# A change to a kernel

A Trainium2 kernel in raw Bass. Each change is traced through the code before it is run; then its result is given, and at the end why.

## The inputs

The reference program's inputs, by name, type and shape:

~~~text
L0_attn_x: float32 [1, 1024, 256]
L0_attn_w_qkv: float32 [256, 768]
L0_attn_w_out: float32 [256, 256]
L0_attn_decay_param: float32 [16]
L0_ffn_router_w: float32 [8, 256]
L0_ffn_w_gate_up: float32 [8, 256, 1024]
L0_ffn_w_down: float32 [8, 512, 256]
L0_ffn_shared_gate_up: float32 [256, 1024]
L0_ffn_shared_down: float32 [512, 256]
~~~

## The kernel

This version passes the check below. Parts that the changes do not touch are left out, as marked.

~~~python
from contextlib import ExitStack
import concourse.bass as bass
from concourse import mybir
ALU = mybir.AluOpType
ACT = mybir.ActivationFunctionType
AX = mybir.AxisListType
F32 = mybir.dt.float32
F32R = mybir.dt.float32r
BF16 = mybir.dt.bfloat16
I32 = mybir.dt.int32
P = 128
HEADS = 16
EPS_LN = 1e-5
EPS_DEN = 1e-6
SLOTS = 144
HS = SLOTS // 2
WARM = 14
def build(nc, x, w_qkv, w_out, decay_param, router_w, w_gate_up, w_down, shared_gate_up, shared_down, out):
    _, T, D = x.shape
    E, _, F2 = w_gate_up.shape
    F = F2 // 2
    NT = T // P
    KC = D // P
    FC = F // P
    NH = T // 512
    TH = NT // NH
    HC = HEADS // KC
    HD = D // HEADS
    TILES = (T + E * (SLOTS - 1)) // SLOTS
    STEPS = (T - 1) // SLOTS
    ROWS = (TILES + 2) * SLOTS
    x_rows = x.rearrange("a (i p) d -> p (a i) d", p=P)
    out_rows = out.rearrange("a (i p) d -> p (a i) d", p=P)
    sorted_rows = nc.dram_tensor("sorted_rows", (ROWS, D), F32, kind="Internal").ap()
    rden_rows = nc.dram_tensor("rden_rows", (NT * D, P), F32, kind="Internal").ap()
    with ExitStack() as ctx:
        def sb(name, shape, dt):
            return ctx.enter_context(nc.sbuf_tensor(name, shape, dt))
        def sem(name):
            return ctx.enter_context(nc.semaphore(name))
        ident = sb("ident", [P, P], F32)
        before = sb("before", [P, P], BF16)
        ones = sb("ones", [P, P], BF16)
        nothing = sb("nothing", [P, P], BF16)
# ... lines 45 to 47 left out
        spread = sb("spread", [HEADS, KC, P], F32)
# ... lines 49 to 54 left out
        ZK = 16
        ZW = ROWS * D // P // ZK
        zeros = sb("zeros", [P, ZW], F32)
        x_sb = sb("x_sb", [P, NT, D], F32)
        xn = sb("xn", [P, NT, D], F32)
        bn = sb("bn", [P, NT, 6], F32)
        mv = sb("mv", [P, NT, 2], F32)
# ... lines 62 to 65 left out
        rstd = sb("rstd", [P, NT], F32)
        shift = sb("shift", [P, NT], F32)
        xT_hi = sb("xT_hi", [P, KC, T], F32R)
        xT_lo = sb("xT_lo", [P, KC, T], F32R)
        router = sb("router", [E, D], F32)
        rT = sb("rT", [P, KC, 2, E], F32R)
# ... lines 72 to 89 left out
        wqkv = sb("wqkv", [P, KC, 3 * D], F32)
        wqkv_hi = sb("wqkv_hi", [P, KC, 3 * D], F32R)
        wqkv_lo = sb("wqkv_lo", [P, KC, 3 * D], F32R)
# ... lines 93 to 96 left out
        dec_h = sb("dec_h", [HEADS, 1], F32)
        decay = sb("decay", [P, KC], F32)
# ... lines 99 to 120 left out
        early = wqkv[:, :, :].rearrange("p c n -> p (c n)")
        xg = early[0:HS, 0:2 * D].rearrange("p (j d) -> p j d", j=2)
        xgT = k_sb[:, 0:KC * SLOTS].rearrange("p (c s) -> p c s", c=KC)
        hr = early[:, 2 * D:2 * D + FC * SLOTS].rearrange("p (f s) -> p f s", f=FC)
        lrow = early[0:2 * E, 0:T].rearrange("p (n t) -> p n t", n=NH)
        second_hi = wqkv_hi[:, :, :].rearrange("p c n -> p (c n)")
        second_lo = wqkv_lo[:, :, :].rearrange("p c n -> p (c n)")
        sdn_hi = second_hi[:, 0:FC * D].rearrange("p (f d) -> p f d", f=FC)
# ... lines 129 to 136 left out
        ps = ctx.enter_context(nc.psum_tensor("ps", [P, 8, 512], F32))
        ROUTE = 6
        logit_ps = ps[:, 7, 0:NT * 2 * E].rearrange("p (i h e) -> p e i h", h=2, e=E)
        rank_ps = ps[:, ROUTE, 128:128 + NT * E]
        count_ps = ps[:, ROUTE, 192:192 + NT * E]
        s_x = [sem(f"s_x{n}") for n in range(2 * NH)]
        s_router = sem("s_router")
        s_dec = sem("s_dec")
        s_wqkv = sem("s_wqkv")
        s_wout = sem("s_wout")
        s_sgu = sem("s_sgu")
        s_sdn = sem("s_sdn")
# ... lines 149 to 154 left out
        s_rstd = sem("s_rstd")
        s_xn = sem("s_xn")
        s_xna = sem("s_xna")
        s_xT = sem("s_xT")
        s_rT = sem("s_rT")
        s_rhi = sem("s_rhi")
        s_rlo = sem("s_rlo")
        s_xhi = sem("s_xhi")
        s_xlo = sem("s_xlo")
        s_lrow = sem("s_lrow")
        s_lcopy = sem("s_lcopy")
        s_logit = sem("s_logit")
        s_top = sem("s_top")
        s_gexp = sem("s_gexp")
# ... lines 169 to 171 left out
        s_plan = sem("s_plan")
        s_xs = sem("s_xs")
        s_scatter = sem("s_scatter")
        s_whk = sem("s_whk")
        s_whi = sem("s_whi")
        s_wlo = sem("s_wlo")
        s_dece = sem("s_dece")
        s_dech = sem("s_dech")
        s_decp = sem("s_decp")
        s_qkv = sem("s_qkv")
        s_er = sem("s_er")
        s_kv = sem("s_kv")
        s_q = sem("s_q")
# ... lines 185 to 223 left out
        s_dve = sem("s_dve")
# ... lines 225 to 227 left out
        gate_bank = [4, 0, 2, 4] + [2, 0, 4, 2]
        def three(o, w_hi, w_lo, m_hi, m_lo, start, stop):
            nc.tensor.matmul(o, w_hi, m_hi, start=start, stop=False)
            nc.tensor.matmul(o, w_hi, m_lo, start=False, stop=False)
            return nc.tensor.matmul(o, w_lo, m_hi, start=False, stop=stop)
        @block.sync
        def _(sp):
            for n in range(2 * NH):
                two = slice(2 * n, 2 * n + 2)
                sp.dma_start(x_sb[:, two, :], x_rows[:, two, :]).then_inc(s_x[n], 16)
            sp.dma_start(router[:, :], router_w).then_inc(s_router, 16)
            sp.dma_start(dec_in[:, :], decay_param.rearrange("(h o) -> h o", o=1)).then_inc(s_dec, 16)
            sp.dma_start(wqkv[:, :, :], w_qkv.rearrange("(c p) n -> p c n", p=P)).then_inc(s_wqkv, 16)
            sp.wait_ge(s_wqkv, 16)
            sp.dma_start(sgu[:, :, :], shared_gate_up.rearrange("(c p) n -> p c n", p=P)).then_inc(s_sgu, 16)
            sp.wait_ge(s_const, 1)
            sp.dma_start(sorted_rows.rearrange("r d -> (r d)").rearrange("(p k w) -> p k w", p=P, k=ZK),
                         zeros[:, :].unsqueeze(1).broadcast_to([P, ZK, ZW])).then_inc(s_zero, 16)
            sp.dma_start(sdn[:, :, :], shared_down.rearrange("(c p) n -> p c n", p=P)).then_inc(s_sdn, 16)
            sp.dma_start(wout[:, :, :], w_out.rearrange("(c p) n -> p c n", p=P)).then_inc(s_wout, 16)
            for e in range(2):
                sp.dma_start(gu[e][:, :, :], gu_dram[e]).then_inc(s_gu[e], 16)
                sp.dma_start(dn[e][:, :, :], dn_dram[e]).then_inc(s_dn[e], 16)
            def refill(i, p):
                done = sp.value_load(plan[0:1, bass.ds(2 * i + p, 1)], min_val=1, max_val=TILES)
                sp.wait_ge(s_gup, 2 * done)
                sp.dma_start(gu[p][:, :, :], gu_dram[bass.ds(2 * i + (p + 2), 1)].rearrange("e p c n -> p (e c) n")).then_inc(s_gu[p], 16)
                sp.wait_ge(s_down, done)
                sp.dma_start(dn[p][:, :, :], dn_dram[bass.ds(2 * i + (p + 2), 1)].rearrange("e p c n -> p (e c) n")).then_inc(s_dn[p], 16)
            sp.wait_ge(s_scatter, 16 * NT)
            sp.wait_ge(s_wlo, 3)
            sp.dma_start(xg, sorted_rows[SLOTS:2 * SLOTS, :].rearrange("(j p) d -> p j d", p=HS)).then_inc(s_xg0, 16)
            sp.wait_ge(s_rdTc, 1)
            sp.dma_start(rden_rows.rearrange("(q d) t -> q d t", d=HD), rdT[:, :].unsqueeze(1).broadcast_to([NT * HEADS, HD, P])).then_inc(s_rdram, 16)
            sp.wait_ge(s_plan, 1)
            with sp.Fori(0, E // 2 - 1) as i:
                for p in range(2):
                    refill(i, p)
            sp.wait_ge(s_rdram, 16)
            for c in range(KC):
                sp.dma_start(rspread[:, c, :].rearrange("p (i t) -> p i t", i=NT),
                             rden_rows.rearrange("(i c p) t -> c p i t", c=KC, p=P)[c]).then_inc(s_spread, 16)
            for i in range(NT):
                sp.wait_ge(s_fin, i + 1)
                sp.dma_start(out_rows[:, i, :], x_sb[:, i, :]).then_inc(s_out, 16)
            sp.wait_ge(s_out, 16 * NT)
        @block.gpsimd
        def _(pool):
            pool.memset(eps[:, :], EPS_LN)
            pool.memset(zeros[:, :], 0.0).then_inc(s_const, 1)
            pool.memset(ident[:, :], 0.0).then_inc(s_const, 1)
            pool.memset(ones[:, :], 1.0).then_inc(s_const, 1)
            pool.memset(nothing[:, :], 0.0)
            pool.memset(head_of[:, :], 1.0).then_inc(s_const, 1)
            pool.memset(spread[:, :, :], 1.0).then_inc(s_const, 1)
            pool.wait_ge(s_const, 5)
            pool.affine_select(out=ident[:, :], in_=ident[:, :], compare_op=ALU.not_equal, fill=1.0,
# ... lines 285 to 305 left out
            pool.tensor_copy(em[:, :], em_int[:, :]).then_inc(s_const, 1)
            pool.tensor_copy(steps[:, :, 1:], steps_int[:, :, 1:]).then_inc(s_const, 1)
            pool.memset(steps[:, :, 0:1], -1.0).then_inc(s_const, 1)
            for k, j in enumerate((1, 2, 0)):
                if k == 0:
                    pool.wait_ge(s_whk, 1)
                else:
                    pool.wait_ge(s_whi, k)
                cols = slice(j * D, (j + 1) * D)
                pool.tensor_tensor(wqkv_lo[:, :, cols], wqkv[:, :, cols], wqkv_hi[:, :, cols].bitcast(F32), ALU.subtract).then_inc(s_wlo, 1)
            def sgu_low(c):
                for h in range(2):
                    pool.wait_ge(s_shi, 2 * c + (h + 1))
                    cols = slice(h * F, (h + 1) * F)
                    pool.tensor_tensor(sgu_lo[:, c, cols], sgu[:, c, cols], sgu_hi[:, c, cols].bitcast(F32), ALU.subtract).then_inc(s_slo, 1)
            sgu_low(0)
            pool.wait_ge(s_zero, 16)
# ... lines 323 to 327 left out
            pool.wait_ge(s_qmin, 1)
            pool.tensor_tensor(q_sb[:, c, n * 512:(n + 1) * 512], ez[:, 1, :], rz[:, 1, :], ALU.add).then_inc(s_q, 1)
            sgu_low(1)
            pool.wait_ge(s_slot, 1)
            for i in range(NT):
                pool.wait_ge(s_xs, i + 1)
                pool.indirect_dma_start(sorted_rows, bass.IndirectOffsetOnAxis(ap=slot_row[:, i:i + 1], axis=0),
                                        xn[:, i, :], None).then_inc(s_scatter, 16)
            pool.wait_ge(s_q, 2 * NH)
            for c in range(KC):
                pool.tensor_tensor(kvsum[:, c, :], q_sb[:, c, :], kvsum[:, c, :], ALU.mult).then_inc(s_qkv_sum, 1)
            pool.wait_ge(s_plan, 1)
            total = pool.value_load(plan[0:1, E - 1:E], min_val=E, max_val=TILES)
# ... lines 341 to 347 left out
            pool.wait_ge(s_phi, 2)
            pool.tensor_tensor(wout_lo, wout[:, :, :], wout_hi.bitcast(F32), ALU.subtract).then_inc(s_plo, 1)
            pool.wait_ge(s_ystore, 16 * total + 32)
            pool.sem_inc(s_stored, 1)
# ... lines 352 to 358 left out
        @block.scalar
        def _(act):
            A = nc.scalar.activation
            def norm(n):
                act.wait_ge(s_rstd, n + 1)
                for i in (n * TH + 2, n * TH + 3):
                    A(xn[:, i, :], x_sb[:, i, :], ACT.Identity, scale=rstd[:, i:i + 1], bias=shift[:, i:i + 1]).then_inc(s_xna, 1)
            def x_hi(n):
                act.wait_ge(s_xT, TH * (n + 1))
                for c in range(KC):
                    A(xT_hi[:, c, n * 512:(n + 1) * 512], ps[:, 4 + c, :], ACT.Copy).then_inc(s_xhi, 1)
            act.wait_ge(s_const, 1)
            A(root_eps[:, :], eps[:, :], ACT.Sqrt)
            act.wait_ge(s_var, 1)
            A(sd[:, 0:TH], mv[:, 0:TH, 1], ACT.Sqrt, bias=eps[:, 0:1]).then_inc(s_sd, 1)
            norm(0)
            act.wait_ge(s_rT, 1)
            A(rT[:, :, 0, :], ps[:, 7, 0:KC * E].rearrange("p (c e) -> p c e", e=E), ACT.Copy).then_inc(s_rhi, 1)
            x_hi(0)
            act.wait_ge(s_wqkv, 16)
            for j in (2, 0):
                A(wqkv_hi[:, :, j * D:(j + 1) * D], wqkv[:, :, j * D:(j + 1) * D], ACT.Copy).then_inc(s_whi, 1)
            act.wait_ge(s_var, 2)
            A(sd[:, TH:NT], mv[:, TH:NT, 1], ACT.Sqrt, bias=eps[:, 0:1]).then_inc(s_sd, 1)
            norm(1)
            act.wait_ge(s_dec, 16)
            A(dec_e[:, :], dec_in[:, :], ACT.Exp, scale=-1.0).then_inc(s_dece, 1)
            def scale_tokens(tiles):
                act.wait_ge(s_xT, NT)
                act.wait_ge(s_slot, 1)
                for i in tiles:
                    A(xn[:, i, :], xn[:, i, :], ACT.Identity, scale=gate[:, i:i + 1]).then_inc(s_xs, 1)
            for a in range(2 * NH):
                if a == 2:
                    act.wait_ge(s_top, 1)
                    A(gexp[:, :], top[:, :], ACT.Exp, scale=-1.0).then_inc(s_gexp, 1)
                for j, t in ((0, 3 * a), (1, 3 * a + 2)):
                    act.wait_ge(s_qkv, t + 1)
                    if a >= 1:
                        act.wait_ge((s_kv, s_q)[j], a)
                    A(ez[:, j, :], ps[:, t % 4, :], ACT.Exp)
                    A(rz[:, j, :], ps[:, t % 4, :], ACT.Relu).then_inc(s_er, 1)
                    if t == 0:
                        x_hi(1)
                    if t == 3:
                        act.wait_ge(s_wlo, 3)
                        act.wait_ge(s_lrow, NH)
                        A(lrow[:, 1, :], ps[0:2 * E, ROUTE, :], ACT.Copy).then_inc(s_lcopy, 1)
                    if t in (8, 9):
                        scale_tokens({8: range(0, 3), 9: range(3, NT)}[t])
                if a < KC:
                    act.wait_ge(s_sgu, 16)
                    for h in range(2):
                        A(sgu_hi[:, a, h * F:(h + 1) * F], sgu[:, a, h * F:(h + 1) * F], ACT.Copy).then_inc(s_shi, 1)
            def sorted_copy(done, bank):
                act.wait_ge(s_xgT, done)
                A(xgT, ps[:, bank, 0:KC * SLOTS].rearrange("p (c s) -> p c s", c=KC), ACT.Copy).then_inc(s_xgc, 1)
            def shared_silu(n):
                for f in range(FC + 1):
# ... lines 418 to 423 left out
                    if n == 0 and f == FC - 1:
                        act.wait_ge(s_sdn, 16)
                        A(sdn_hi, sdn[:, :, :], ACT.Copy).then_inc(s_phi, 1)
                        act.wait_ge(s_wout, 16)
                        A(wout_hi, wout[:, :, :], ACT.Copy).then_inc(s_phi, 1)
                    if n == 1 and f < KC:
                        act.wait_ge(s_att, f + 1)
                        A(att_hi[:, f, :], kvsum[:, f, :], ACT.Copy).then_inc(s_atth, 1)
                    if n == 0 and f == FC:
                        sorted_copy(1, 7)
                        act.wait_ge(s_rdT, 1)
                        A(rdT[:, :], ps[:, ROUTE, 0:P], ACT.Copy).then_inc(s_rdTc, 1)
                    if f >= 1:
                        act.wait_ge(s_sh, k)
                        A(hT_hi[n][:, f - 1, :], h_sb[:, (k - 1) % 2, :], ACT.Copy).then_inc(s_shh, 1)
            act.wait_ge(s_wlo, 3)
            shared_silu(0)
            act.wait_ge(s_q, 2 * NH)
            act.wait_ge(s_plan, 1)
            total = act.value_load(plan[0:1, E - 1:E], min_val=E, max_val=TILES)
            with act.Fori(0, total) as t:
# ... lines 445 to 448 left out
                act.wait_ge(s_down, t + 1)
                A(yT[:, :, :], ps[:, 5:7, 0:SLOTS], ACT.Copy).then_inc(s_yT, 1)
            shared_silu(1)
        @block.vector
        def _(dve):
            steps_done = [0]
            def mark(ins):
                steps_done[0] += 1
                ins.then_inc(s_dve, 1)
                return steps_done[0]
            def need(step):
                dve.wait_ge(s_dve, step)
            def link(ins):
                need(mark(ins))
            V = nc.vector
            def statistics(i):
                if i % 2 == 0:
                    dve.wait_ge(s_x[i // 2], 16)
                return V.bn_stats(bn[:, i, :], x_sb[:, i, :])
            def variances(n):
                for i in range(n * TH, (n + 1) * TH):
                    ins = V.bn_aggr(mv[:, i, :], bn[:, i, :])
                ins.then_inc(s_var, 1)
                dve.wait_ge(s_var, n + 1)
                h = slice(n * TH, (n + 1) * TH)
                V.tensor_scalar(ve[:, h], mv[:, h, 1], EPS_LN, None, ALU.add)
            def normalise(n):
                h = slice(n * TH, (n + 1) * TH)
                dve.wait_ge(s_sd, n + 1)
                link(V.reciprocal(rs[:, h], sd[:, h]))
                link(V.scalar_tensor_tensor(rt[:, h], rs[:, h], -0.5, rs[:, h], ALU.mult, ALU.mult))
                link(V.tensor_tensor(rt[:, h], rt[:, h], ve[:, h], ALU.mult))
                link(V.scalar_tensor_tensor(rstd[:, h], rt[:, h], 1.5, rs[:, h], ALU.add, ALU.mult))
                V.scalar_tensor_tensor(shift[:, h], mv[:, h, 0], -1.0, rstd[:, h], ALU.mult, ALU.mult).then_inc(s_rstd, 1)
                for i in (n * TH, n * TH + 1):
                    V.tensor_scalar(xn[:, i, :], x_sb[:, i, :], mv[:, i, 0:1], rstd[:, i:i + 1], ALU.subtract, ALU.mult).then_inc(s_xn, 1)
            def x_lo(n):
                cols = slice(n * 512, (n + 1) * 512)
                for c in range(KC):
                    dve.wait_ge(s_xhi, 2 * n + c + 1)
                    V.tensor_tensor(xT_lo[:, c, cols], ps[:, 4 + c, :], xT_hi[:, c, cols].bitcast(F32), ALU.subtract).then_inc(s_xlo, 1)
            em_b = em[:, :].unsqueeze(2).broadcast_to([P, E, NT])
            flat = "p e i -> p (e i)"
            def choose():
                dve.wait_ge(s_logit, 1)
                link(V.tensor_reduce(logits[:, :, :], logit_ps, AX.X, ALU.add))
                V.tensor_reduce(top[:, :], logits[:, :, :].rearrange("p e i -> p i e"), AX.X, ALU.max).then_inc(s_top, 1)
                dve.wait_ge(s_top, 1)
                link(V.tensor_tensor(is_top[:, :, :], logits[:, :, :], top[:, :].unsqueeze(1).broadcast_to([P, E, NT]), ALU.is_equal))
                dve.wait_ge(s_const, 19)
                link(V.tensor_tensor(cand[:, :, :], is_top[:, :, :], em_b, ALU.mult))
                link(V.tensor_reduce(first[:, :], cand[:, :, :].rearrange("p e i -> p i e"), AX.X, ALU.min))
                V.tensor_tensor(chosen[:, :, :], em_b, first[:, :].unsqueeze(1).broadcast_to([P, E, NT]), ALU.is_equal).then_inc(s_chosen, 1)
            def place():
                dve.wait_ge(s_rank, 1)
# ... lines 504 to 524 left out
            link(ins)
            variances(0)
            normalise(0)
            dve.wait_ge(s_wqkv, 16)
            V.tensor_copy(wqkv_hi[:, :, D:2 * D], wqkv[:, :, D:2 * D]).then_inc(s_whk, 1)
            dve.wait_ge(s_rhi, 1)
            V.tensor_tensor(rT[:, :, 1, :], ps[:, 7, 0:KC * E].rearrange("p (c e) -> p c e", e=E),
                            rT[:, :, 0, :].bitcast(F32), ALU.subtract).then_inc(s_rlo, 1)
            statistics(TH)
            statistics(TH + 1)
            x_lo(0)
            statistics(TH + 2)
            link(statistics(TH + 3))
            variances(1)
            normalise(1)
            dve.wait_ge(s_wlo, 3)
            dve.wait_ge(s_lrow, 1)
            V.tensor_copy(lrow[:, 0, :], ps[0:2 * E, ROUTE, :]).then_inc(s_lcopy, 1)
            dve.wait_ge(s_dece, 1)
            link(V.tensor_scalar(dec_1[:, :], dec_e[:, :], 1.0, None, ALU.add))
            V.reciprocal(dec_h[:, :], dec_1[:, :]).then_inc(s_dech, 1)
            for a in range(2 * NH):
                n, c = a // 2, a % 2
# ... lines 548 to 550 left out
                link(V.scalar_tensor_tensor(k_sb[:, :], ez[:, 0, :], 1.0, rz[:, 0, :], ALU.min, ALU.add))
                dve.wait_ge(s_qkv, 3 * a + 2)
                V.tensor_tensor(kv_sb[:, :], k_sb[:, :], ps[:, (3 * a + 1) % 4, :], ALU.mult).then_inc(s_kv, 1)
                if a == 0:
                    x_lo(1)
                    dve.wait_ge(s_decp, 1)
                    link(V.tensor_copy(decay[:, :], ps[:, 7, 64:64 + KC]))
                if a == 1:
                    choose()
                V.tensor_tensor_scan(ksum[:, c, cols], rate, k_sb[:, :], ksum[:, c, n * 512 - 1:n * 512] if n else 0.0, ALU.mult, ALU.add)
# ... lines 561 to 564 left out
                if a != 1:
                    dve.wait_ge(s_er, 2 * a + 2)
                    V.scalar_tensor_tensor(q_sb[:, c, cols], ez[:, 1, :], 1.0, rz[:, 1, :], ALU.min, ALU.add).then_inc(s_q, 1)
            def q_ksum(c, n):
                cols = slice(n * 512, (n + 1) * 512)
                V.tensor_tensor(ksum[:, c, cols], q_sb[:, c, cols], ksum[:, c, cols], ALU.mult).then_inc(s_qk, 1)
            def shared_hidden(n, f):
                k = n * FC + f
                if f < FC:
                    dve.wait_ge(s_ss, k + 1)
                    dve.wait_ge(s_sg, 2 * k + 2)
                    if k >= 2:
                        dve.wait_ge(s_shl, k - 1)
                    V.tensor_tensor(h_sb[:, k % 2, :], silu_sb[n][:, k % 2, :], ps[:, gate_bank[k] + 1, :], ALU.mult).then_inc(s_sh, 1)
                if f >= 1:
                    dve.wait_ge(s_shh, k)
                    V.tensor_tensor(hT_lo[n][:, f - 1, :], h_sb[:, (k - 1) % 2, :], hT_hi[n][:, f - 1, :].bitcast(F32), ALU.subtract).then_inc(s_shl, 1)
            dve.wait_ge(s_slo, 4)
            dve.wait_ge(s_q, 2 * NH)
            for c in range(KC):
                q_ksum(c, 0)
# ... lines 586 to 595 left out
            dve.wait_ge(s_phi, 2)
            V.tensor_tensor(sdn_lo, sdn[:, :, :], sdn_hi.bitcast(F32), ALU.subtract).then_inc(s_plo, 1)
            def rows_copy(t):
                dve.wait_ge(s_yback, t + 1)
                dve.wait_ge(s_ystore, 16 * t + 16)
                V.tensor_copy(yrow[:, :, :].rearrange("p j d -> p (j d)"), ps[0:HS, 7, :]).then_inc(s_yrow, 1)
            dve.wait_ge(s_plan, 1)
            total = dve.value_load(plan[0:1, E - 1:E], min_val=E, max_val=TILES)
            with dve.Fori(0, total) as t:
                for h in range(2):
                    dve.wait_ge(s_silu, 2 * t + (h + 1))
                    V.tensor_tensor(hr[:, 2 * h:2 * h + 2, :].rearrange("p f s -> p (f s)"), act_sb[:, h, 0:2 * SLOTS],
                                    ps[:, 2 * h + 1, 0:2 * SLOTS], ALU.mult).then_inc(s_hr, 1)
                    if h == 0:
                        rows_copy(t)
# ... lines 611 to 613 left out
            for c in range(KC):
                V.tensor_tensor(kvsum[:, c, :], kvsum[:, c, :], rspread[:, c, :], ALU.mult).then_inc(s_att, 1)
            for f in range(FC + 1):
                shared_hidden(1, f)
                if f < KC:
                    dve.wait_ge(s_atth, f + 1)
                    V.tensor_tensor(att_lo[:, f, :], kvsum[:, f, :], att_hi[:, f, :].bitcast(F32), ALU.subtract).then_inc(s_attl, 1)
            for i in range(TH):
                dve.wait_ge(s_acc, i + 1)
                V.tensor_tensor(x_sb[:, i, :], x_sb[:, i, :], ps[:, 4 + i, 0:D], ALU.add).then_inc(s_sum, 1)
            dve.wait_ge(s_gather, 16 * NT)
            for i in range(NT):
                if i < TH:
                    dve.wait_ge(s_sum, i + 1)
                V.tensor_tensor(x_sb[:, i, :], x_sb[:, i, :], y_tok[:, i, :], ALU.add).then_inc(s_fin if i < TH else s_sum, 1)
            for i in range(TH, NT):
                dve.wait_ge(s_acc, i + 1)
                dve.wait_ge(s_sum, i + 1)
                V.tensor_tensor(x_sb[:, i, :], x_sb[:, i, :], ps[:, 4 + i % TH, 0:D], ALU.add).then_inc(s_fin, 1)
        @block.tensor
        def _(pe):
            mm = nc.tensor.matmul
            tr = nc.tensor.transpose
            def transpose_tokens(n):
                for j in range(TH):
                    i = n * TH + j
                    if j < 2:
                        pe.wait_ge(s_xn, 2 * n + j + 1)
                    else:
                        pe.wait_ge(s_xna, 2 * n + j - 1)
                    if n and j == 0:
                        pe.wait_ge(s_xlo, 2)
                    for c in range(KC):
                        ins = tr(ps[:, 4 + c, j * P:(j + 1) * P], xn[:, i, c * P:(c + 1) * P], ident[:, :])
                    ins.then_inc(s_xT, 1)
            def router_logits(n):
                pe.wait_ge(s_rlo, 1)
                pe.wait_ge(s_xlo, 2 * n + 2)
                if n:
                    pe.wait_ge(s_lcopy, 1)
                cols = slice(n * 512, (n + 1) * 512)
                both = ps[0:2 * E, ROUTE, :]
                mm(both, rT[:, 0, :, :].rearrange("p h e -> p (h e)"), xT_hi[:, 0, cols], start=True, stop=False)
                for c in range(KC):
                    mm(both[0:E, :], rT[:, c, 0, :], xT_lo[:, c, cols], start=False, stop=False, skip_group_check=True)
                mm(both, rT[:, 1, :, :].rearrange("p h e -> p (h e)"), xT_hi[:, 1, cols], start=False, stop=True).then_inc(s_lrow, 1)
            def transpose_logits():
                pe.wait_ge(s_q, 1)
                pe.wait_ge(s_lcopy, NH)
                for i in range(NT):
                    n, j = i // TH, i % TH
                    ins = tr(ps[:, 7, i * 2 * E:(i + 1) * 2 * E], lrow[:, n, j * P:(j + 1) * P], ident[0:2 * E, 0:2 * E])
                ins.then_inc(s_logit, 1)
            def ranks():
                pe.wait_ge(s_chosen, 1)
                pick = chosen[:, :, :].rearrange("p e i -> p (e i)")
                mm(rank_ps, before[:, :], pick, start=True, stop=True)
                mm(count_ps, ones[:, :], pick, start=True, stop=True).then_inc(s_rank, 1)
            def qkv_tile(t):
                a, j = t // 3, (1, 2, 0)[t % 3]
                n, c = a // 2, a % 2
                if t == 0:
                    pe.wait_ge(s_whk, 1)
                else:
                    if t < 3:
                        pe.wait_ge(s_whi, t)
                    pe.wait_ge(s_xlo, 2 * n + 2)
                if t >= 4:
                    u = t - 4
                    if u % 3 == 1:
                        pe.wait_ge(s_kv, u // 3 + 1)
                    else:
                        pe.wait_ge(s_er, 2 * (u // 3) + (1 if u % 3 == 0 else 2))
                rows = slice(n * 512, (n + 1) * 512)
                cols = slice(j * D + c * P, j * D + (c + 1) * P)
                o = ps[:, t % 4, :]
                def hi_hi():
                    for kc in range(KC):
                        if t == 0:
                            pe.wait_ge(s_xhi, kc + 1)
                        mm(o, wqkv_hi[:, kc, cols], xT_hi[:, kc, rows], start=(kc == 0), stop=False)
                def hi_lo(last):
                    for kc in range(KC):
                        if t == 0:
                            pe.wait_ge(s_xlo, kc + 1)
                        ins = mm(o, wqkv_hi[:, kc, cols], xT_lo[:, kc, rows], start=False, stop=last and kc == KC - 1)
                    return ins
                def lo_hi(last):
                    if t < 3:
                        pe.wait_ge(s_wlo, t + 1)
                    for kc in range(KC):
                        ins = mm(o, wqkv_lo[:, kc, cols], xT_hi[:, kc, rows], start=False, stop=last and kc == KC - 1)
                    return ins
                hi_hi()
                if t == 0:
                    lo_hi(False)
                    ins = hi_lo(True)
                else:
                    hi_lo(False)
                    ins = lo_hi(True)
                ins.then_inc(s_qkv, 1)
            def shared_tile(n, f, u, total=None):
                k = n * FC + f
                if k == 0:
                    pe.wait_ge(s_slo, 3 + u)
                if k == 1 and u == 0:
                    pe.wait_ge(s_er, 4 * NH - 1)
                if k == 2 and u == 0:
                    pe.wait_ge(s_er, 4 * NH)
                    pe.wait_ge(s_kv, 2 * NH)
                if f == 3:
                    pe.wait_ge((s_ss, s_sh)[u], k - 2)
                if k == 6 and u == 0:
                    pe.wait_ge(s_xgc, total + 1)
                    pe.wait_ge(s_yT, total + 1)
                for kc in range(KC):
                    if (k, u, kc) == (FC - 1, 1, 1):
                        transpose_sorted(7, s_xg0, 16)
                    col = u * F + f * P
                    ins = three(ps[:, gate_bank[k] + u, :], sgu_hi[:, kc, col:col + P], sgu_lo[:, kc, col:col + P],
                                xT_hi[:, kc, n * 512:(n + 1) * 512], xT_lo[:, kc, n * 512:(n + 1) * 512], kc == 0, kc == KC - 1)
                ins.then_inc(s_sg, 1)
            def denominators(tiles):
                pe.wait_ge(s_qk, KC * (max(tiles) // TH + 1))
                for i in tiles:
                    for c in range(KC):
                        col = i * HEADS + c * HC
                        ins = mm(ps[:, ROUTE, col:col + HC], ksum[:, c, i * P:(i + 1) * P], head_of[:, :], start=True, stop=True)
                return ins
            def transpose_sorted(bank, s_load, loaded):
                pe.wait_ge(s_load, loaded)
                for c in range(KC):
                    for j in range(2):
                        col = c * SLOTS + j * HS
                        ins = tr(ps[:, bank, col:col + HS], xg[:, j, c * P:(c + 1) * P], ident[0:HS, 0:HS])
                ins.then_inc(s_xgT, 1)
            def transpose_back(copied):
                pe.wait_ge(s_yT, copied)
                for c in range(KC):
                    for j in range(2):
                        ins = tr(ps[0:HS, 7, j * D + c * P:j * D + (c + 1) * P], yT[:, c, j * HS:(j + 1) * HS], ident[:, :])
                ins.then_inc(s_yback, 1)
            pe.wait_ge(s_const, 3)
            with pe.Fori(0, WARM) as _i:
                mm(ps[:, 0, :], ones[:, :], ones[:, :].unsqueeze(1).broadcast_to([P, 4, P]), start=True, stop=True)
            pe.wait_ge(s_const, 11)
            pe.wait_ge(s_router, 16)
            for c in range(KC):
                ins = tr(ps[:, 7, c * E:(c + 1) * E], router[:, c * P:(c + 1) * P], ident[0:E, 0:E])
            ins.then_inc(s_rT, 1)
            transpose_tokens(0)
            for t in range(3):
                qkv_tile(t)
            router_logits(0)
            qkv_tile(3)
            transpose_tokens(1)
            pe.wait_ge(s_dech, 1)
            for c in range(KC):
                ins = mm(ps[:, 7, 64 + c:65 + c], spread[:, c, :], dec_h[:, :], start=True, stop=True)
            ins.then_inc(s_decp, 1)
            qkv_tile(4)
            qkv_tile(5)
            router_logits(1)
            qkv_tile(6)
            transpose_logits()
            qkv_tile(7)
            qkv_tile(8)
            ranks()
            for t in range(9, 11):
                qkv_tile(t)
            ends = []
            def read_end():
                e = len(ends)
                ends.append(pe.value_load(plan[0:1, e:e + 1], min_val=e + 1, max_val=TILES))
# ... lines 788 to 799 left out
            pe.wait_ge(s_rden, 1)
            tr(ps[:, ROUTE, 0:P], rden[:, :], ident[:, :]).then_inc(s_rdT, 1)
            pe.wait_ge(s_sh, FC - 1)
            for e in range(E):
# ... lines 804 to 838 left out
            def finish(n):
                for i in range(n * TH, (n + 1) * TH):
                    j = i % TH
                    if n:
                        pe.wait_ge(s_sum, i - TH + 1)
                    rows = slice(j * P, (j + 1) * P)
                    o = ps[:, 4 + j, 0:D]
# ... lines 846 to 860 left out
_INS = ['L0_attn_x', 'L0_attn_w_qkv', 'L0_attn_w_out', 'L0_attn_decay_param', 'L0_ffn_router_w', 'L0_ffn_w_gate_up',
        'L0_ffn_w_down', 'L0_ffn_shared_gate_up', 'L0_ffn_shared_down']
_OUTS = [((1, 1024, 256), 'float32')]
def kernel(**inputs):
# ... lines 865 to 870 left out
    for name in _INS:
        a = _np.ascontiguousarray(inputs[name])
        arrays[f"in_{name}_dram"] = a
        args.append(nc.dram_tensor(f"in_{name}_dram", a.shape, _mybir.dt.from_np(a.dtype), kind="ExternalInput").ap())
    for i, (shape, dtype) in enumerate(_OUTS):
        dt = _mybir.dt.from_np(_np.dtype(dtype))
        args.append(nc.dram_tensor(f"out_{i}_dram", shape, dt, kind="ExternalOutput").ap())
# ... lines 878 to 881 left out
~~~

## The check

Each version is built for the chip and then run in the instruction-level simulator with its race detector on. The run must end, and the outputs must be finite and agree with the reference within bounds. A version can fail by a data race, a semaphore race, a deadlock, NaN or inf, wrong values, a read of memory that it has not written, or a refusal by the build. The simulator fills memory that was never written with NaN and refuses most reads of bytes that still belong to an earlier tile. The race detector takes semaphore waits and drains, with what follows from them, as order. Queue order serves between TensorE's matmuls and transposes, except in the row-tile case below; on another engine it does not order a compute instruction's write after an earlier compute instruction's read, whatever the distance. It also counts as data races, when nothing orders them, two engines on one PSUM bank and 32-partition quadrant, reads included; two matmuls from different row tiles of one tiling mode into one bank and quadrant; and two Pool instructions in which different Q7 cores both read or both write the same 16 partitions, the cores being counted from each operand's start partition. A wait on an engine's compute instruction covers its earlier compute instructions. Most reads of SBUF or PSUM bytes last written under another tensor's name are refused, padding included.

## Change 1, to the kernel above

~~~diff
--- before.py
+++ after.py
@@ -122,7 +122,6 @@
         xg = early[0:HS, 0:2 * D].rearrange("p (j d) -> p j d", j=2)
         xgT = k_sb[:, 0:KC * SLOTS].rearrange("p (c s) -> p c s", c=KC)
         hr = early[:, 2 * D:2 * D + FC * SLOTS].rearrange("p (f s) -> p f s", f=FC)
-        lrow = early[0:2 * E, 0:T].rearrange("p (n t) -> p n t", n=NH)
         second_hi = wqkv_hi[:, :, :].rearrange("p c n -> p (c n)")
         second_lo = wqkv_lo[:, :, :].rearrange("p c n -> p (c n)")
         sdn_hi = second_hi[:, 0:FC * D].rearrange("p (f d) -> p f d", f=FC)
@@ -137,12 +136,14 @@
         ps = ctx.enter_context(nc.psum_tensor("ps", [P, 8, 512], F32))
         ROUTE = 6
         logit_ps = ps[:, 7, 0:NT * 2 * E].rearrange("p (i h e) -> p e i h", h=2, e=E)
+        rT_ps = ps[:, 7, 256:256 + KC * E].rearrange("p (c e) -> p c e", e=E)
+        decay_ps = ps[:, 7, 320:320 + KC]
         rank_ps = ps[:, ROUTE, 128:128 + NT * E]
         count_ps = ps[:, ROUTE, 192:192 + NT * E]
         s_x = [sem(f"s_x{n}") for n in range(2 * NH)]
         s_router = sem("s_router")
         s_dec = sem("s_dec")
-        s_wqkv = sem("s_wqkv")
+        s_wqkv = [sem(f"s_wqkv{j}") for j in range(3)]
         s_wout = sem("s_wout")
         s_sgu = sem("s_sgu")
         s_sdn = sem("s_sdn")
@@ -155,14 +156,13 @@
         s_rstd = sem("s_rstd")
         s_xn = sem("s_xn")
         s_xna = sem("s_xna")
+        s_xnp = sem("s_xnp")
         s_xT = sem("s_xT")
         s_rT = sem("s_rT")
         s_rhi = sem("s_rhi")
         s_rlo = sem("s_rlo")
-        s_xhi = sem("s_xhi")
+        s_xhi = [sem(f"s_xhi{c}") for c in range(KC)]
         s_xlo = sem("s_xlo")
-        s_lrow = sem("s_lrow")
-        s_lcopy = sem("s_lcopy")
         s_logit = sem("s_logit")
         s_top = sem("s_top")
         s_gexp = sem("s_gexp")
@@ -172,7 +172,6 @@
         s_plan = sem("s_plan")
         s_xs = sem("s_xs")
         s_scatter = sem("s_scatter")
-        s_whk = sem("s_whk")
         s_whi = sem("s_whi")
         s_wlo = sem("s_wlo")
         s_dece = sem("s_dece")
@@ -237,8 +236,7 @@
                 sp.dma_start(x_sb[:, two, :], x_rows[:, two, :]).then_inc(s_x[n], 16)
             sp.dma_start(router[:, :], router_w).then_inc(s_router, 16)
             sp.dma_start(dec_in[:, :], decay_param.rearrange("(h o) -> h o", o=1)).then_inc(s_dec, 16)
-            sp.dma_start(wqkv[:, :, :], w_qkv.rearrange("(c p) n -> p c n", p=P)).then_inc(s_wqkv, 16)
-            sp.wait_ge(s_wqkv, 16)
+            sp.wait_ge(s_wqkv[2], 16)
             sp.dma_start(sgu[:, :, :], shared_gate_up.rearrange("(c p) n -> p c n", p=P)).then_inc(s_sgu, 16)
             sp.wait_ge(s_const, 1)
             sp.dma_start(sorted_rows.rearrange("r d -> (r d)").rearrange("(p k w) -> p k w", p=P, k=ZK),
@@ -306,13 +304,22 @@
             pool.tensor_copy(em[:, :], em_int[:, :]).then_inc(s_const, 1)
             pool.tensor_copy(steps[:, :, 1:], steps_int[:, :, 1:]).then_inc(s_const, 1)
             pool.memset(steps[:, :, 0:1], -1.0).then_inc(s_const, 1)
-            for k, j in enumerate((1, 2, 0)):
-                if k == 0:
-                    pool.wait_ge(s_whk, 1)
-                else:
-                    pool.wait_ge(s_whi, k)
+            def w_hi(j):
                 cols = slice(j * D, (j + 1) * D)
+                pool.wait_ge(s_wqkv[j], 16)
+                pool.tensor_copy(wqkv_hi[:, :, cols], wqkv[:, :, cols]).then_inc(s_whi, 1)
+            def w_lo(k, j):
+                cols = slice(j * D, (j + 1) * D)
+                pool.wait_ge(s_whi, k)
                 pool.tensor_tensor(wqkv_lo[:, :, cols], wqkv[:, :, cols], wqkv_hi[:, :, cols].bitcast(F32), ALU.subtract).then_inc(s_wlo, 1)
+            w_hi(1)
+            pool.wait_ge(s_rstd, 1)
+            pool.tensor_scalar(xn[:, TH - 1, :], x_sb[:, TH - 1, :], mv[:, TH - 1, 0:1], rstd[:, TH - 1:TH], ALU.subtract, ALU.mult).then_inc(s_xnp, 1)
+            w_lo(1, 1)
+            w_hi(2)
+            w_lo(2, 2)
+            w_hi(0)
+            w_lo(3, 0)
             def sgu_low(c):
                 for h in range(2):
                     pool.wait_ge(s_shi, 2 * c + (h + 1))
@@ -359,28 +366,27 @@
         @block.scalar
         def _(act):
             A = nc.scalar.activation
-            def norm(n):
-                act.wait_ge(s_rstd, n + 1)
-                for i in (n * TH + 2, n * TH + 3):
-                    A(xn[:, i, :], x_sb[:, i, :], ACT.Identity, scale=rstd[:, i:i + 1], bias=shift[:, i:i + 1]).then_inc(s_xna, 1)
             def x_hi(n):
                 act.wait_ge(s_xT, TH * (n + 1))
-                for c in range(KC):
-                    A(xT_hi[:, c, n * 512:(n + 1) * 512], ps[:, 4 + c, :], ACT.Copy).then_inc(s_xhi, 1)
+                A(xT_hi[:, 0, n * 512:(n + 1) * 512], ps[:, 4, :], ACT.Copy).then_inc(s_xhi[0], 1)
+            w_qkv_p = w_qkv.rearrange("(c p) n -> p c n", p=P)
+            for j in (1, 2, 0):
+                cols = slice(j * D, (j + 1) * D)
+                act.dma_start(wqkv[:, :, cols], w_qkv_p[:, :, cols]).then_inc(s_wqkv[j], 16)
             act.wait_ge(s_const, 1)
             A(root_eps[:, :], eps[:, :], ACT.Sqrt)
             act.wait_ge(s_var, 1)
             A(sd[:, 0:TH], mv[:, 0:TH, 1], ACT.Sqrt, bias=eps[:, 0:1]).then_inc(s_sd, 1)
-            norm(0)
+            act.wait_ge(s_rstd, 1)
+            A(xn[:, 2, :], x_sb[:, 2, :], ACT.Identity, scale=rstd[:, 2:3], bias=shift[:, 2:3]).then_inc(s_xna, 1)
             act.wait_ge(s_rT, 1)
-            A(rT[:, :, 0, :], ps[:, 7, 0:KC * E].rearrange("p (c e) -> p c e", e=E), ACT.Copy).then_inc(s_rhi, 1)
+            A(rT[:, :, 0, :], rT_ps, ACT.Copy).then_inc(s_rhi, 1)
             x_hi(0)
-            act.wait_ge(s_wqkv, 16)
-            for j in (2, 0):
-                A(wqkv_hi[:, :, j * D:(j + 1) * D], wqkv[:, :, j * D:(j + 1) * D], ACT.Copy).then_inc(s_whi, 1)
             act.wait_ge(s_var, 2)
             A(sd[:, TH:NT], mv[:, TH:NT, 1], ACT.Sqrt, bias=eps[:, 0:1]).then_inc(s_sd, 1)
-            norm(1)
+            act.wait_ge(s_rstd, 2)
+            for i in (TH + 2, TH + 3):
+                A(xn[:, i, :], x_sb[:, i, :], ACT.Identity, scale=rstd[:, i:i + 1], bias=shift[:, i:i + 1]).then_inc(s_xna, 1)
             act.wait_ge(s_dec, 16)
             A(dec_e[:, :], dec_in[:, :], ACT.Exp, scale=-1.0).then_inc(s_dece, 1)
             def scale_tokens(tiles):
@@ -400,10 +406,6 @@
                     A(rz[:, j, :], ps[:, t % 4, :], ACT.Relu).then_inc(s_er, 1)
                     if t == 0:
                         x_hi(1)
-                    if t == 3:
-                        act.wait_ge(s_wlo, 3)
-                        act.wait_ge(s_lrow, NH)
-                        A(lrow[:, 1, :], ps[0:2 * E, ROUTE, :], ACT.Copy).then_inc(s_lcopy, 1)
                     if t in (8, 9):
                         scale_tokens({8: range(0, 3), 9: range(3, NT)}[t])
                 if a < KC:
@@ -482,11 +484,13 @@
                 V.scalar_tensor_tensor(shift[:, h], mv[:, h, 0], -1.0, rstd[:, h], ALU.mult, ALU.mult).then_inc(s_rstd, 1)
                 for i in (n * TH, n * TH + 1):
                     V.tensor_scalar(xn[:, i, :], x_sb[:, i, :], mv[:, i, 0:1], rstd[:, i:i + 1], ALU.subtract, ALU.mult).then_inc(s_xn, 1)
-            def x_lo(n):
+            def x_hi(n):
+                dve.wait_ge(s_xT, TH * (n + 1))
+                V.tensor_copy(xT_hi[:, 1, n * 512:(n + 1) * 512], ps[:, 5, :]).then_inc(s_xhi[1], 1)
+            def x_lo(n, c):
                 cols = slice(n * 512, (n + 1) * 512)
-                for c in range(KC):
-                    dve.wait_ge(s_xhi, 2 * n + c + 1)
-                    V.tensor_tensor(xT_lo[:, c, cols], ps[:, 4 + c, :], xT_hi[:, c, cols].bitcast(F32), ALU.subtract).then_inc(s_xlo, 1)
+                dve.wait_ge(s_xhi[c], n + 1)
+                V.tensor_tensor(xT_lo[:, c, cols], ps[:, 4 + c, :], xT_hi[:, c, cols].bitcast(F32), ALU.subtract).then_inc(s_xlo, 1)
             em_b = em[:, :].unsqueeze(2).broadcast_to([P, E, NT])
             flat = "p e i -> p (e i)"
             def choose():
@@ -525,21 +529,20 @@
             link(ins)
             variances(0)
             normalise(0)
-            dve.wait_ge(s_wqkv, 16)
-            V.tensor_copy(wqkv_hi[:, :, D:2 * D], wqkv[:, :, D:2 * D]).then_inc(s_whk, 1)
-            dve.wait_ge(s_rhi, 1)
-            V.tensor_tensor(rT[:, :, 1, :], ps[:, 7, 0:KC * E].rearrange("p (c e) -> p c e", e=E),
-                            rT[:, :, 0, :].bitcast(F32), ALU.subtract).then_inc(s_rlo, 1)
             statistics(TH)
             statistics(TH + 1)
-            x_lo(0)
+            x_hi(0)
             statistics(TH + 2)
             link(statistics(TH + 3))
+            dve.wait_ge(s_rhi, 1)
+            V.tensor_tensor(rT[:, :, 1, :], rT_ps, rT[:, :, 0, :].bitcast(F32), ALU.subtract).then_inc(s_rlo, 1)
             variances(1)
+            x_lo(0, 0)
             normalise(1)
-            dve.wait_ge(s_wlo, 3)
-            dve.wait_ge(s_lrow, 1)
-            V.tensor_copy(lrow[:, 0, :], ps[0:2 * E, ROUTE, :]).then_inc(s_lcopy, 1)
+            x_lo(0, 1)
+            x_hi(1)
+            x_lo(1, 0)
+            x_lo(1, 1)
             dve.wait_ge(s_dece, 1)
             link(V.tensor_scalar(dec_1[:, :], dec_e[:, :], 1.0, None, ALU.add))
             V.reciprocal(dec_h[:, :], dec_1[:, :]).then_inc(s_dech, 1)
@@ -552,9 +555,8 @@
                 dve.wait_ge(s_qkv, 3 * a + 2)
                 V.tensor_tensor(kv_sb[:, :], k_sb[:, :], ps[:, (3 * a + 1) % 4, :], ALU.mult).then_inc(s_kv, 1)
                 if a == 0:
-                    x_lo(1)
                     dve.wait_ge(s_decp, 1)
-                    link(V.tensor_copy(decay[:, :], ps[:, 7, 64:64 + KC]))
+                    link(V.tensor_copy(decay[:, :], decay_ps))
                 if a == 1:
                     choose()
                 V.tensor_tensor_scan(ksum[:, c, cols], rate, k_sb[:, :], ksum[:, c, n * 512 - 1:n * 512] if n else 0.0, ALU.mult, ALU.add)
@@ -639,8 +641,10 @@
                     i = n * TH + j
                     if j < 2:
                         pe.wait_ge(s_xn, 2 * n + j + 1)
+                    elif i == TH - 1:
+                        pe.wait_ge(s_xnp, 1)
                     else:
-                        pe.wait_ge(s_xna, 2 * n + j - 1)
+                        pe.wait_ge(s_xna, (1, j)[n])
                     if n and j == 0:
                         pe.wait_ge(s_xlo, 2)
                     for c in range(KC):
@@ -649,34 +653,28 @@
             def router_logits(n):
                 pe.wait_ge(s_rlo, 1)
                 pe.wait_ge(s_xlo, 2 * n + 2)
+                for i in range(n * TH, (n + 1) * TH):
+                    rows = slice(i * P, (i + 1) * P)
+                    both = ps[:, 7, i * 2 * E:(i + 1) * 2 * E]
+                    def hi(c):
+                        return mm(both, xT_hi[:, c, rows], rT[:, c, :, :].rearrange("p h e -> p (h e)"), start=(c == 0), stop=(c == KC - 1))
+                    hi(0)
+                    for c in range(KC):
+                        mm(both[:, 0:E], xT_lo[:, c, rows], rT[:, c, 0, :], start=False, stop=False, skip_group_check=True)
+                    ins = hi(1)
                 if n:
-                    pe.wait_ge(s_lcopy, 1)
-                cols = slice(n * 512, (n + 1) * 512)
-                both = ps[0:2 * E, ROUTE, :]
-                mm(both, rT[:, 0, :, :].rearrange("p h e -> p (h e)"), xT_hi[:, 0, cols], start=True, stop=False)
-                for c in range(KC):
-                    mm(both[0:E, :], rT[:, c, 0, :], xT_lo[:, c, cols], start=False, stop=False, skip_group_check=True)
-                mm(both, rT[:, 1, :, :].rearrange("p h e -> p (h e)"), xT_hi[:, 1, cols], start=False, stop=True).then_inc(s_lrow, 1)
-            def transpose_logits():
-                pe.wait_ge(s_q, 1)
-                pe.wait_ge(s_lcopy, NH)
-                for i in range(NT):
-                    n, j = i // TH, i % TH
-                    ins = tr(ps[:, 7, i * 2 * E:(i + 1) * 2 * E], lrow[:, n, j * P:(j + 1) * P], ident[0:2 * E, 0:2 * E])
-                ins.then_inc(s_logit, 1)
+                    ins.then_inc(s_logit, 1)
             def ranks():
                 pe.wait_ge(s_chosen, 1)
                 pick = chosen[:, :, :].rearrange("p e i -> p (e i)")
                 mm(rank_ps, before[:, :], pick, start=True, stop=True)
                 mm(count_ps, ones[:, :], pick, start=True, stop=True).then_inc(s_rank, 1)
-            def qkv_tile(t):
+            def qkv_parts(t):
                 a, j = t // 3, (1, 2, 0)[t % 3]
                 n, c = a // 2, a % 2
-                if t == 0:
-                    pe.wait_ge(s_whk, 1)
+                if t < 3:
+                    pe.wait_ge(s_whi, t + 1)
                 else:
-                    if t < 3:
-                        pe.wait_ge(s_whi, t)
                     pe.wait_ge(s_xlo, 2 * n + 2)
                 if t >= 4:
                     u = t - 4
@@ -690,28 +688,36 @@
                 def hi_hi():
                     for kc in range(KC):
                         if t == 0:
-                            pe.wait_ge(s_xhi, kc + 1)
+                            pe.wait_ge(s_xhi[kc], 1)
                         mm(o, wqkv_hi[:, kc, cols], xT_hi[:, kc, rows], start=(kc == 0), stop=False)
-                def hi_lo(last):
-                    for kc in range(KC):
-                        if t == 0:
-                            pe.wait_ge(s_xlo, kc + 1)
-                        ins = mm(o, wqkv_hi[:, kc, cols], xT_lo[:, kc, rows], start=False, stop=last and kc == KC - 1)
-                    return ins
-                def lo_hi(last):
+                def lo_hi():
                     if t < 3:
                         pe.wait_ge(s_wlo, t + 1)
                     for kc in range(KC):
-                        ins = mm(o, wqkv_lo[:, kc, cols], xT_hi[:, kc, rows], start=False, stop=last and kc == KC - 1)
-                    return ins
+                        mm(o, wqkv_lo[:, kc, cols], xT_hi[:, kc, rows], start=False, stop=False)
+                def hi_lo(kc):
+                    if t < 3:
+                        pe.wait_ge(s_xlo, kc + 1)
+                    return mm(o, wqkv_hi[:, kc, cols], xT_lo[:, kc, rows], start=False, stop=(kc == KC - 1))
+                return hi_hi, lo_hi, hi_lo
+            def qkv_tile(t):
+                hi_hi, lo_hi, hi_lo = qkv_parts(t)
                 hi_hi()
-                if t == 0:
-                    lo_hi(False)
-                    ins = hi_lo(True)
-                else:
-                    hi_lo(False)
-                    ins = lo_hi(True)
-                ins.then_inc(s_qkv, 1)
+                lo_hi()
+                hi_lo(0)
+                hi_lo(1).then_inc(s_qkv, 1)
+            def qkv_first():
+                parts = []
+                for t in range(3):
+                    parts.append(qkv_parts(t))
+                    hi_hi, lo_hi, _ = parts[t]
+                    hi_hi()
+                    lo_hi()
+                for kc in range(KC):
+                    for t in range(3):
+                        ins = parts[t][2](kc)
+                        if kc == KC - 1:
+                            ins.then_inc(s_qkv, 1)
             def shared_tile(n, f, u, total=None):
                 k = n * FC + f
                 if k == 0:
@@ -754,30 +760,29 @@
                         ins = tr(ps[0:HS, 7, j * D + c * P:j * D + (c + 1) * P], yT[:, c, j * HS:(j + 1) * HS], ident[:, :])
                 ins.then_inc(s_yback, 1)
             pe.wait_ge(s_const, 3)
-            with pe.Fori(0, WARM) as _i:
-                mm(ps[:, 0, :], ones[:, :], ones[:, :].unsqueeze(1).broadcast_to([P, 4, P]), start=True, stop=True)
+            def keep_busy(k):
+                with pe.Fori(0, k) as _i:
+                    mm(ps[:, 0, :], ones[:, :], ones[:, :].unsqueeze(1).broadcast_to([P, 4, P]), start=True, stop=True)
+            keep_busy(WARM)
             pe.wait_ge(s_const, 11)
             pe.wait_ge(s_router, 16)
             for c in range(KC):
-                ins = tr(ps[:, 7, c * E:(c + 1) * E], router[:, c * P:(c + 1) * P], ident[0:E, 0:E])
+                ins = tr(rT_ps[:, c, :], router[:, c * P:(c + 1) * P], ident[0:E, 0:E])
             ins.then_inc(s_rT, 1)
             transpose_tokens(0)
-            for t in range(3):
-                qkv_tile(t)
+            keep_busy(3)
+            qkv_first()
             router_logits(0)
+            transpose_tokens(1)
             qkv_tile(3)
-            transpose_tokens(1)
             pe.wait_ge(s_dech, 1)
             for c in range(KC):
-                ins = mm(ps[:, 7, 64 + c:65 + c], spread[:, c, :], dec_h[:, :], start=True, stop=True)
+                ins = mm(decay_ps[:, c:c + 1], spread[:, c, :], dec_h[:, :], start=True, stop=True)
             ins.then_inc(s_decp, 1)
             qkv_tile(4)
-            qkv_tile(5)
             router_logits(1)
-            qkv_tile(6)
-            transpose_logits()
-            qkv_tile(7)
-            qkv_tile(8)
+            for t in range(5, 9):
+                qkv_tile(t)
             ranks()
             for t in range(9, 11):
                 qkv_tile(t)
~~~

### Trace

1. The diff's hunks, in order.
 - `lrow` is dropped. `rT_ps` (bank 7, columns 256 up) and `decay_ps` (bank 7, columns 320-321) are named.
 - `s_wqkv` becomes three semaphores and `s_xhi` becomes two. `s_xnp` is added; `s_lrow`, `s_lcopy` and `s_whk` go.
 - SP loses the w_qkv load; ACT issues it as three column loads.
 - Pool makes all three `wqkv_hi` parts and tile 3 of `xn`.
 - ACT keeps `x_hi` for c=0 (bank 4), `xn` tile 2, and tiles 6 and 7.
 - DVE takes `x_hi` for c=1 (bank 5). `x_lo` is split per c and all of it moves ahead of the main loop.
 - PE: `router_logits` writes token-major straight into bank 7, columns 0-255. `transpose_logits` is removed. The first three qkv tiles interleave as `qkv_first`, and `keep_busy(3)` is added.
 - The PE order becomes router_logits(0), transpose_tokens(1), tile 3, decay matmuls, tile 4, router_logits(1), tiles 5 to 8.

2. Bank 7 columns. Is there overlap? The passing code's `logit_ps` takes NT*2*E columns with NT=8. The new start of 256 fits E=16: 8*32=256. `rT_ps` then takes 2*16=32 columns, 256-287, and `decay_ps` 320-321. All lie inside 512, so no bytes overlap.

3. Weight loads. `act.dma_start(wqkv[:, :, cols], ...)` raises `s_wqkv[j]` by 16, one DMA per semaphore. Pool's `w_hi(j)` waits `s_wqkv[j]` at 16. `w_lo(k, j)` waits `s_whi` at k, with the calls in order 1, 2, 0, so k=1,2,3 match. PE waits `s_whi` at t+1 and `s_wlo` at t+1, and its column order (1, 2, 0) agrees. The Trainium skill's DMA page states that a DMA issued from ACT is hardware generated, so the queue is legal. No cast occurs, since both sides are F32.

4. Tile 3 of `xn`. Pool waits `s_rstd` at 1. DVE raises that after writing `rstd` through `link`, and after its own waits on `s_x`, so `x_sb`, `mv` and `rstd` are ready. PE waits `s_xnp` at 1 for i=3. For tile 2 `s_xna` is 1; for tiles 6 and 7, `(1, j)[1]` gives 2 and 3, matching ACT's increments.

5. Can the early chain deadlock?
 - PE transposes tiles 0 to 3 and `s_xT` reaches 4.
 - ACT runs x_hi c=0 after `s_rT`, and DVE runs x_hi c=1. DVE needs `s_rhi`, which ACT raises before x_hi(0).
 - `variances(1)` raises `s_var` to 2, ACT makes `s_sd` 2, and `x_lo(0, 0)` needs `s_xhi[0]` at 1. Then normalise(1) and `x_lo(0, 1)` follow.
 - PE finishes qkv_first at `s_xlo` 2 and `s_wlo` 3, runs router_logits(0), then transposes tiles 4 to 7, so `s_xT` reaches 8.
 - ACT's x_hi(1) follows tile 0's Relu, with `s_qkv` at 1. DVE's x_hi(1) needs only `s_xT` at 8. Both x_lo(1) calls then run and `s_xlo` reaches 4.
 - DVE's `dec_h` waits `s_dece`, which ACT raises before its loop. PE's decay matmuls follow.
 The chain advances at every point.

6. Banks 4 and 5. transpose_tokens(1) waits `s_xlo` at 2, after both x_lo(0) reads, and those waited on the x_hi reads. ACT reads bank 4 while DVE reads bank 5; DVE touches bank 4 only after `s_xhi[0]`. No conflict.

7. `qkv_first` keeps three accumulation groups open, in banks 0, 1 and 2. Each first matmul clears only its own bank. `keep_busy(3)` writes bank 0 earlier on the same queue. Tile 0 raises `s_qkv` only after its last matmul, so ACT's read of bank 0 is ordered.

8. Accumulation in router_logits: `hi(0)` starts, two lo matmuls add to the first E columns, and `hi(1)` stops. The next i's start clears bits across bank 7, but the earlier groups are closed and their data stay. The values hold.

9. First router write against earlier bank 7 readers. ACT reads `rT_ps` and then raises `s_rhi`; DVE waits for it, reads `rT_ps` and raises `s_rlo`; router_logits waits `s_rlo` at 1. That closes router_logits(0). The decay matmuls follow router_logits(0) on PE, and no reader is active at that time.

10. Removed waits. `transpose_logits` held `pe.wait_ge(s_q, 1)` and was the later writer of bank 7. For a=0 DVE raises `s_q` after `link(V.tensor_copy(decay[:, :], ...))`, so that wait ordered the decay read before the next bank 7 write. The old router_logits(1) wrote bank 6. The new one writes bank 7. What now orders DVE's read of `decay_ps` before it?

11. PE after the decay matmuls (`s_decp` 1):
 - `qkv_tile(4)`: n=0, so `s_xlo` at 2. u=0 gives `pe.wait_ge(s_er, 1)`, raised by ACT after tile 0's Relu. ACT's work up to that point waits on nothing after the decay copy.
 - `router_logits(1)`: `s_rlo` at 1, then `s_xlo` at 2*1+2=4. The fourth increment comes from `x_lo(1, 1)`, which stands before DVE's main loop.
 - Then `mm(both, ...)` for i=4 writes bank 7, columns 128-159, on all 128 partitions.
 DVE order: `x_lo(1, 1)`, the `dec_1` and `dec_h` work, loop a=0, the `k_sb` step, `s_qkv` at 2, `kv_sb` with `s_kv` 1, `dve.wait_ge(s_decp, 1)`, then the copy of `decay_ps`, which is bank 7 on all partitions. `s_decp` orders the copy after the decay matmuls. No wait of PE before router_logits(1) names `s_q`, `s_kv` or any increment at or after this copy.

12. Could another engine carry the order? `s_er` at 1 is ACT's a=0, j=0, and ACT's printed waits before it cover DVE only up to `s_rstd` 2. `s_dech` precedes the copy. Tile 5's wait on `s_kv` at 1 comes after router_logits(1), and its increment precedes the copy anyway. Nothing closes it.

13. Disjoint columns do not help. The Trainium skill's PSUM page says a TensorE write and a VectorE read on one bank and 32-partition quadrant collide even at different addresses, so semaphores must guard by bank and quadrant. Here the bank is 7 and all four quadrants are shared.

14. Remaining places. The `wqkv` reuse for `hr`: DVE waits `s_slo` at 4 before the shared and expert work, and Pool raises that after all three `w_lo`, so the dropped `s_wlo` wait on DVE leaves no gap. SP's load of `xg` still waits `s_wlo` at 3. `choose` reads `logit_ps` after `s_logit`, raised by the last router matmul, and the printed PE work up to `ranks` writes other banks.

15. Weighing: the only open fault is the unordered pair on bank 7, DVE's decay copy against PE's router_logits(1). It comes from the lost `s_q` wait and holds on every schedule as a missing order. Deadlock, values and operand legality traced clean in the printed lines. The forecast is a data race by PSUM bank conflict.

Verdict before the run: it fails with a data race (chance of passing: 5 in 100).

### Result

The version failed with a data race.

~~~text
PsumBankConflict: PSUM bank conflict (core 0): DVE READ(ps) and the earlier PE WRITE(ps) both use PSUM bank 7, partitions 0-31, and nothing orders them: the earlier instruction is PE instruction #96 and engine DVE is only synchronized with PE instructions through #77.
Prior Instruction I-931 :  PE Matmult out=[dt.float32@ps_set+3696:[[4096, 128], [1, 16]]] in=[dt.float32r@rT_set:[[32, 128], [1, 16]], dt.float32r@xT_hi_set+896:[[2048, 128], [1, 128]]] start_tensor_calc=True stop_tensor_calc=False tile_size=(128, 128) tile_position=(0, 0) 
Current Instruction I-580 : DVE TensorCopy wait:S[s_decp]>=1 out=[dt.float32@decay_set:[[2, 128], [1, 2]]] in=[dt.float32@ps_set+3904:[[4096, 128], [1, 2]]]  update:S[s_dve]++1
~~~

## Trying a fix

Step 11 found this fault. I-580 is DVE's copy of `decay_ps`, behind `s_decp` at 1; I-931, PE #96, is a `router_logits(1)` matmul at column 128 of bank 7. DVE is ordered with PE only through #77. PE needs back the `s_q` wait that step 10 missed.

~~~diff
--- before.py
+++ after.py
@@ -653,4 +653,6 @@
             def router_logits(n):
                 pe.wait_ge(s_rlo, 1)
+                if n:
+                    pe.wait_ge(s_q, 1)
                 pe.wait_ge(s_xlo, 2 * n + 2)
                 for i in range(n * TH, (n + 1) * TH):
~~~

The first `s_q` increment is DVE's at a=0, behind the linked copy, so every bank 7 write of `router_logits(1)` now follows that read. The new risk is a deadlock: DVE reaches the increment through `s_decp` 1 and `s_er` 2, the latter needing `s_qkv` 3, and PE has raised both sources before this wait. The left-out DVE lines in the a=0 pass are likely free of later PE work. A fault hidden behind the first remains possible. Chance of passing: 88 in 100.

The patched version passed the check.

The run confirms that the restored wait orders the pair and that the `a=0` pass does not deadlock, on which the forecast guessed at left-out lines; it was not run on a chip. "at column 128 of bank 7" is false: 3696 - 3584 = 112. Step 10 did not miss the wait but named it. The patch cures the fault; `router_logits(1)` gives up overlap with DVE's scan and first `q_sb` step. A wait for the increment of `s_dve` that the linked copy already makes would order less.

## Why change 1 failed

The check's rule decides the case: two engines on one PSUM bank and 32-partition quadrant race unless something orders them, a read against a write included, whatever the columns.

In the passing kernel `router_logits(1)` wrote bank 6, and the next printed writer of bank 7, `transpose_logits`, held `pe.wait_ge(s_q, 1)`, raised after the decay copy.

A chip can be harmed: the Trainium skill's PSUM page says such an overlap raises an error and mostly gives the reader wrong data. That needs the accesses to coincide in time; not run.

The trace in hindsight. The cause was reached in steps 10 to 13.

The number of experts was guessed. The message's `rT` row of 32 equals KC*2*E with KC=2, so E is 8.

Step 1's "columns 0-255" should be 0-127. Step 2's "fits E=16: 8*32=256" should be 8*16=128, and its "2*16=32 columns, 256-287" should be 2*8=16 columns, 256-271. Step 11's "columns 128-159" for i=4 should be 64-79. None of these moves the bank, so the finding stands. Step 12's "only up to `s_rstd` 2" holds for ACT's direct waits alone: its wait on `s_qkv` at 1 also covers DVE's second `s_xlo`, in `x_lo(0, 1)`, through PE. That still precedes the copy.

The failing run settles that disjoint columns do not help and that no unseen wait ordered the pair. The patched version shows that the one wait on `s_q` was enough for the check.

To carry over. When a change moves matmul output into a PSUM bank, or drops a wait before such a write, list every VectorE or ScalarE read or write of the same bank and 32-partition quadrants, at any column, and find what orders each of them before or after the matmul's write.
